# A change to a kernel

A Trainium2 kernel in raw Bass. Each change is traced through the code before it is run; then its result is given, and at the end why.

## The inputs

From the reference program:

~~~python
kernel_name = 'mk_decoder_preln_d1_seqx_r4_7b2e3e'
~~~

The reference program's inputs, by name, type and shape:

~~~text
x: float32 [4, 512, 512]
ctx_512: float32 [4, 1601, 128]
L0_attn_wq: float32 [512, 512]
L0_attn_bq: float32 [512]
L0_attn_wk: float32 [512, 512]
L0_attn_bk: float32 [512]
L0_attn_wv: float32 [512, 512]
L0_attn_bv: float32 [512]
L0_attn_wo: float32 [512, 512]
L0_attn_bo: float32 [512]
L0_xattn_Wq: float32 [512, 512]
L0_xattn_Wkv_expand: float32 [1024, 128]
L0_xattn_Wout: float32 [512, 512]
L0_ffn_proj1: float32 [2048, 512]
L0_ffn_proj1_bias: float32 [2048]
L0_ffn_proj2: float32 [512, 2048]
L0_ffn_proj2_bias: float32 [512]
L0_ffn_gate_w: float32 [512, 8]
~~~

## The kernel

This version passes the check below. Parts that the changes do not touch are left out, as marked.

~~~python
from contextlib import ExitStack
import concourse.bass as bass
from concourse import mybir
F32 = mybir.dt.float32
F32R = mybir.dt.float32r
BF16 = mybir.dt.bfloat16
ALU = mybir.AluOpType
ACT = mybir.ActivationFunctionType
AX = mybir.AxisListType
P = 128
BATCH = 4
SEQ = 512
DIM = 512
HEAD = 32
LATENT = 128
HIDDEN = 2048
KT = DIM // P
GROUPS = 4
HPG = 4
SELF, CROSS = 0, 1
WQ, WK, WV, WO = range(4)
WKV2, WO2, WQ2 = 0, 1, 2
CTX_SLICE = 2
CHUNKS = HIDDEN // P
CHUNK = 2 * DIM
CHUNK_ORDER = [6, 7, 4, 5, 0, 1, 2, 3] + list(range(8, CHUNKS))
STACK = 3 * HEAD
SCALE = float(HEAD) ** -0.5
EPS = 1e-5
MASKED = -1e30
EARLY = 6
FIRST_UPS = 4
CHUNKS_AHEAD = EARLY - FIRST_UPS
SMALL = 5
DMA = 16
UNITS = 2 * BATCH * GROUPS
FIRST_CROSS = BATCH * GROUPS
# ... lines 38 to 61 stand in the diff
    return [(first + (i + 0.5) * step, item) for i, item in enumerate(items)]
def pe_order(u):
    b, g = divmod(u, GROUPS)
# ... lines 65 to 78 stand in the diff
        work += spread([("up", i, k) for i in range(2) for k in range(KT)], 1.0, 13.0)
    work.append((body + 2.0, "sums", 0, 0))
    fill = []
    if u + 3 < UNITS:
        work += spread([("Q", u + 3, k) for k in range(KT)], *places["q"])
        fill = [("K", u + 3, k) for k in range(pieces_of("K", u + 3))]
    rest = []
    if g == 0:
        for what, t in (("Wo", 0), ("xT", 0), ("xT", 1), ("Wo", 1), ("xT", 2), ("xT", 3), ("Wo", 2), ("Wo", 3)):
# ... lines 88 to 93 left out
    if rest:
        work += spread(fill, *places["k"])
        work += spread(rest[:-TAIL], places["rest"], body)
        fill = rest[-TAIL:]
# ... lines 98 to 100 left out
    work = sorted((item if len(item) == 4 else (item[0], *item[1]) for item in work), key=lambda item: item[0])
    at = {item[1:]: n for n, item in enumerate(work)}
    assert [item[2] for item in work if item[1] == "values"] == list(range(KT))
# ... lines 104 to 106 left out
def pieces_of(what, which):
    cross = which >= BATCH if what == "V" else layer_of(which) == CROSS
# ... lines 109 to 111 left out
    if what in ("Q", "K"):
# ... lines 113 to 120 left out
PROLOGUE = [("xT", 0, t) for t in range(KT)] + [("Q", 0), ("K", 0), ("V", 0, 0), ("V", 0, 1), ("Q", 1), ("K", 1),
                                                ("V", 0, 2), ("V", 0, 3), ("Q", 2), ("K", 2)]
EPILOGUE = [("Wo", LAST, t) for t in range(KT)]
PE_ORDER = [pe_order(u) for u in range(UNITS)]
def act_order(u):
    places = PLACES[layer_of(u)]
    work = []
    for place, what, which, piece in PE_ORDER[u]:
        _, _, last = use_of(u, what, which, piece)
        if what in ("scores", "turn"):
            work.append((place, what, which))
        elif last and what in ("Q", "K", "xT"):
# ... lines 133 to 139 stand in the diff
    work = []
    for place, what, which, piece in PE_ORDER[u]:
        _, _, last = use_of(u, what, which, piece)
        if what == "max":
            work.append((place, what, which))
        elif what == "sums":
            work.append((place + 0.2, "divide", 0))
        elif last:
            work.append((place + (0.9 if what in ("Q", "K", "xT") else 0.3), what, which))
# ... lines 149 to 152 left out
    return sorted(work, key=lambda item: item[0])
ACT_ORDER = [act_order(u) for u in range(UNITS)]
DVE_ORDER = [dve_order(u) for u in range(UNITS)]
def bank_uses():
# ... lines 157 to 160 left out
    high = PROLOGUE + [use_of(u, *item[1:], 0)[0] for u in range(UNITS) for item in ACT_ORDER[u]
                       if use_of(u, *item[1:], 0)[0] is not None]
    high = [name for name in high if name[0] in ("xT", "Q", "K")]
    assert len(full) == len(done) == len(set(full)) and set(full) == set(done)
    return full, {n: i for i, n in enumerate(full)}, {n: i for i, n in enumerate(done)}, {n: i + 1 for i, n in enumerate(high)}
USES, FULL, DONE, HIGHS = bank_uses()
BANK = {name: GENERAL[n % 2] for n, name in enumerate(USES)}
def decoder_layer(nc, x, ctxT, wT, bq, bk, bv, bo, wq2T, wkv2T, wo2T, p1T, b1, p2T, b2, out, scratch):
# ... lines 169 to 171 left out
    with ctx:
        def sem(name):
            return ctx.enter_context(nc.semaphore(name))
        def sb(name, shape, dt, scope=ctx):
            return scope.enter_context(nc.sbuf_tensor(name, shape, dt))
        x_res = sb("x_res", [P, BATCH * KT, DIM], F32)
        xTH = sb("xTH", [P, KT, SEQ], F32R)
        xTL = sb("xTL", [P, KT, SEQ], F32R)
        raw = sb("raw", [P, CHUNK], F32)
        ident = sb("ident", [P, P], F32)
# ... lines 182 to 188 stand in the diff
        rstd = sb("rstd", [P, KT], F32)
        mhalf = sb("mhalf", [P, KT], F32)
        spare = sb("spare", [P, 1], F32)
        epsc = sb("epsc", [P, KT], F32)
        b1c = sb("b1c", [P, CHUNKS], F32)
        bqc = sb("bqc", [P, GROUPS], F32)
        bkc = sb("bkc", [P, GROUPS], F32)
        m_cols = sb("m_cols", [P, KT, STACK + HPG], F32)
        attn = ExitStack()
        WH = sb("WH", [P, 4, KT, DIM], F32R, attn)
        stackQ = sb("stackQ", [P, 2, HPG, SEQ], F32R, attn)
        stackK = sb("stackK", [P, 2, HPG, SEQ], F32R, attn)
        WL = sb("WL", [P, 4, KT, DIM], F32R, attn)
        PT = sb("PT", [P, 8, SEQ], F32, attn)
# ... lines 203 to 205 left out
        V = sb("V", [P, KT, DIM], F32, attn)
        P_sum = sb("P_sum", [P, HPG, SEQ], F32, attn)
        attn.close()
        ffn = ExitStack()
        FH = sb("FH", [P, CHUNKS, CHUNK], F32R, ffn)
        FL = sb("FL", [P, CHUNKS, CHUNK], F32R, ffn)
# ... lines 212 to 221 left out
        PS = ctx.enter_context(nc.psum_tensor("PS", [P, 8, 512], F32))
        S_BANK, T_BANK, O_BANK, R_BANK, G_BANK = 0, 2, 4, 5, 6
# ... lines 224 to 229 left out
        consts = sem("consts")
        wH_ready = sem("wH_ready")
        w_ready = sem("w_ready")
        raw_loaded = [sem("raw_loaded0"), sem("raw_loaded1")]
        raw_high = sem("raw_high")
        raw_split = sem("raw_split")
# ... lines 236 to 242 left out
        g_full = sem("g_full")
# ... lines 244 to 247 left out
        m_copied = sem("m_copied")
        s_full = sem("s_full")
        s_done = sem("s_done")
# ... lines 251 to 256 stand in the diff
        o_done = sem("o_done")
        oH_done = sem("oH_done")
        oL_done = sem("oL_done")
        fw_loaded = [sem("fw_loaded0"), sem("fw_loaded1")]
# ... lines 261 to 286 left out
        def H(b, i):
            first = isinstance(b, int) and b == 0 and i < FIRST_UPS
            return PS[:, ACC_BANK + i if first else H_BANK + i % 2, :]
        def fraw(i):
            return (raw, raw2)[i % 2][:, :]
        def ctx_slice(j):
# ... lines 293 to 336 stand in the diff
        @block.sync
        def _(sp):
            sp.dma_start(x_res[:, 0:KT, :], x_t[0]).then_inc(x_loaded, DMA)
            for m, buf in ((WQ, PT[:, 0:4, :]), (WK, PT[:, 4:8, :]), (WV, V[:, :, :])):
                sp.dma_start(buf, wT[m].rearrange("(k p) n -> p k n", p=P)).then_inc(w_loaded[m], DMA)
            sp.wait_ge(w_ready, KT)
            sp.dma_start(PT[:, 0:4, :], wT[WO].rearrange("(k p) n -> p k n", p=P)).then_inc(w_loaded[WO], DMA)
            sp.dma_start(x_res[:, KT:BATCH * KT, :].rearrange("p (b t) n -> p b t n", b=BATCH - 1),
                         x.rearrange("b (t p) n -> p b t n", p=P)[:, 1:BATCH]).then_inc(x_rest_loaded, DMA)
            def store_parts(u, is_k):
                sp.wait_ge(g_done, DONE["QK"[is_k], u] + 1)
                for part in range(2):
                    sp.dma_start(scratch[int(is_k), u % 2, part],
                                 stage[:, 2 * is_k + part, :].bitcast(F32)).then_inc(stored[int(is_k)], DMA)
# ... lines 351 to 357 stand in the diff
                    sp.dma_start(stack[pair:pair + 2 * HEAD, par, :, :].bitcast(F32),
                                 scratch[is_k, par].rearrange("s r h n -> (s r) h n")).then_inc(stack_in[par], DMA)
                    sp.dma_start(stack[single:single + HEAD, par, :, :].bitcast(F32),
                                 scratch[is_k, par, 0]).then_inc(stack_in[par], DMA)
# ... lines 362 to 367 left out
            for u in range(UNITS):
                if u + 2 < UNITS:
                    load_stacks(u + 2)
                if u + 3 < UNITS:
                    store_parts(u + 3, False)
                    store_parts(u + 3, True)
            sp.wait_ge(g_full, FULL["Wo", LAST, KT - 1] + 1)
            sp.dma_start(b2_b[:, :], b2).then_inc(b2_loaded, DMA)
            for i in range(EARLY, CHUNKS):
                if i == EARLY + 1:
# ... lines 378 to 385 stand in the diff
                             x_res[:, bass.ds(b * KT, KT), :]).then_inc(out_stored, DMA)
            for t in range(KT):
                row = (BATCH - 1) * KT + t
                sp.wait_ge(y_done, row + 1)
                sp.dma_start(out_t[BATCH - 1, :, t, :], x_res[:, row, :]).then_inc(out_stored, DMA)
            sp.wait_ge(out_stored, DMA * (BATCH - 1 + KT))
        @block.gpsimd
        def _(pool):
# ... lines 394 to 421 stand in the diff
                pool.wait_ge(veps_done, b + 1)
                pool.tensor_tensor(rstd[:, :], veps[:, :], mhalf[:, :], ALU.pow).then_inc(rstd_done, 1)
            def add_bo(b, t):
                pool.wait_ge(xn_done, b * KT + (t + 1))
# ... lines 426 to 488 stand in the diff
                    root(b + 2)
                if g in (1, 2) and b < BATCH - 1:
                    for t in (0, 1):
                        add_bo(b + 1, 2 * (g - 1) + t)
            low_output(UNITS - 1)
            def ffn_norm(b):
                root(b + 2 * BATCH)
                for t in range(KT):
                    pool.wait_ge(xn_done, b * KT + (2 * BATCH * KT + t + 1))
                    tile = residual(b * KT + t)
                    pool.tensor_tensor(tile, tile, b2_b[:, :], ALU.add).then_inc(b2_added, 1)
            pool.wait_ge(b2_loaded, DMA)
            for t in range(KT):
                pool.wait_ge(xn_done, 2 * BATCH * KT + t + 1)
                pool.tensor_tensor(x_res[:, t, :], x_res[:, t, :], b2_b[:, :], ALU.add).then_inc(b2_added, 1)
# ... lines 504 to 506 left out
        def _(act):
            for dst, src in ((bqc[:, :], bq), (bkc[:, :], bk), (bv_b, bv), (bo_b, bo), (b1c[:, :], b1)):
                act.dma_start(dst, src).then_inc(small_loaded, DMA)
            def high_weight(m, buf):
                act.wait_ge(w_loaded[m], DMA)
                for k in range(KT):
                    nc.scalar.activation(WH[:, m, k, :], buf[:, k, :], ACT.Copy).then_inc(wH_ready, 1)
            def high_xT(b, t):
                name = "xT", b, t
                act.wait_ge(g_full, FULL[name] + 1)
                nc.scalar.activation(xTH[:, :, t * P:(t + 1) * P],
                                     G(name).rearrange("p (k n) -> p k n", k=KT), ACT.Copy).then_inc(g_high, 1)
            def high_QK(u, is_k):
                name = "QK"[is_k], u
                act.wait_ge(g_full, FULL[name] + 1)
                if u:
                    act.wait_ge(stored[int(is_k)], u * STORED)
                if layer_of(u) == SELF:
                    bias = (bkc if is_k else bqc)[:, u % GROUPS:u % GROUPS + 1]
                    nc.scalar.activation(stH[is_k], G(name), ACT.Identity, bias=bias).then_inc(g_high, 1)
                else:
                    nc.scalar.activation(stH[is_k], G(name), ACT.Copy).then_inc(g_high, 1)
            def high_output(u):
                b, g = divmod(u, GROUPS)
                act.wait_ge(o_done, u + 1)
                if g == 0 and b:
# ... lines 533 to 557 stand in the diff
                high_xT(0, t)
            high_weight(WK, PT[:, 4:8, :])
            act.wait_ge(small_loaded, DMA * SMALL)
            high_QK(0, False)
            high_weight(WV, V)
            high_QK(0, True)
            high_weight(WO, PT[:, 0:4, :])
            high_QK(1, False)
            high_QK(1, True)
            copy_max(0)
            high_QK(2, False)
            high_QK(2, True)
# ... lines 570 to 584 stand in the diff
                        high_xT(b + 1, which)
                    else:
                        high_QK(which, what == "K")
            def high_fT(b, t):
                act.wait_ge(f_full, b * KT + (t - (KT - 1)))
                nc.scalar.activation(xTH[:, :, t * P:(t + 1) * P],
                                     F(t).rearrange("p (k n) -> p k n", k=KT), ACT.Copy).then_inc(f_high, 1)
# ... lines 592 to 598 left out
            def high_chunk(i):
                act.wait_ge(fw_loaded[i % 2], DMA * 2 * ((i - EARLY) // 2 + 1))
                nc.scalar.activation(FH[:, CHUNK_ORDER[i], :], fraw(i), ACT.Copy).then_inc(fwH_ready, 1)
            for i in range(CHUNKS):
                if i == 2:
                    high_output(UNITS - 1)
                if i == FIRST_UPS:
                    act.wait_ge(g_full, FULL["Wo", LAST, KT - 1] + 1)
# ... lines 607 to 619 left out
        def _(pe):
# ... lines 621 to 628 left out
            def transpose_x(b, t):
# ... lines 630 to 632 left out
                for k in range(KT):
                    mm = nc.tensor.transpose(G(name)[:, k * P:(k + 1) * P], xn(b, t)[:, k * P:(k + 1) * P], ident[:, :])
                mm.then_inc(g_full, 1)
            def project_QK(u, is_k, pieces=range(KT)):
                name = "QK"[is_k], u
                b, g = divmod(u, GROUPS)
                cross = layer_of(u) == CROSS
                small = cross and is_k
                m = WQ2 if cross else WK if is_k else WQ
                cols = slice(g * P, (g + 1) * P)
# ... lines 643 to 655 left out
                for k in pieces:
                    mm = product(G(name), WH[:, m, k, cols], WL[:, m, k, cols], xTH[:, k, :], xTL[:, k, :],
# ... lines 658 to 660 left out
            def project_V(b, t, pieces=range(KT)):
# ... lines 662 to 665 left out
                if b >= BATCH:
                    at = ctx_slice(b - BATCH)
                    product(G(name), WH[:, WKV2, at, rows], WL[:, WKV2, at, rows],
                            WH[:, WKV2, 1, :], WL[:, WKV2, 1, :], True, True).then_inc(g_full, 1)
                    return
                for k in pieces:
                    mm = product(G(name), xTH[:, k, rows], xTL[:, k, rows], WH[:, WV, k, :], WL[:, WV, k, :],
                                 k == 0, k == KT - 1)
                if KT - 1 in pieces:
                    mm.then_inc(g_full, 1)
            def project_out(b, t, pieces=range(GROUPS)):
                name = "Wo", b, t
                rows = slice(t * P, (t + 1) * P)
                m = WO if b < BATCH else WO2
                if 0 in pieces:
# ... lines 681 to 684 left out
                        pe.wait_ge(oL_done, (b + 1) * GROUPS)
                for g in pieces:
                    mm = product(G(name), oTH[:, g, rows], oTL[:, g, rows], WH[:, m, g, :], WL[:, m, g, :],
# ... lines 688 to 727 stand in the diff
            def four_heads(dst, q0, lhs, rhs, first, last):
                for h in range(HPG):
                    mm = nc.tensor.matmul(PS[h * HEAD:(h + 1) * HEAD, dst, q0:SEQ], lhs(h), rhs(h),
                                          start=first, stop=last)
                return mm
            def weigh_values(u, k):
                b, g = divmod(u, GROUPS)
                if g == 0:
# ... lines 736 to 742 stand in the diff
                if k < KT - 1:
# ... lines 744 to 750 stand in the diff
            def transpose_f(b, t):
                if isinstance(b, int) and b == 1 and t < 2:
                    pe.wait_ge(g_done, DONE["Wo", LAST, KT - 1] + 1)
# ... lines 754 to 756 left out
                for k in range(KT):
                    mm = nc.tensor.transpose(F(t)[:, k * P:(k + 1) * P], xnf[:, t % 2, k * P:(k + 1) * P], ident[:, :])
                mm.then_inc(f_full, 1)
            def up(b, i, pieces=range(KT)):
                j = CHUNK_ORDER[i]
                first = isinstance(b, int) and b == 0
# ... lines 763 to 769 stand in the diff
                            pe.wait_ge(g_done, DONE["xT", 2 * BATCH, KT - 1] + 1)
# ... lines 771 to 777 stand in the diff
                    mm = product(H(b, i), FH[:, j, cols], FL[:, j, cols], xTH[:, k, :], xTL[:, k, :],
                                 k == 0, k == KT - 1)
                    if k == KT - 1:
                        mm.then_inc(h_full, 1)
            def down(b, i):
                j = CHUNK_ORDER[i]
# ... lines 784 to 786 left out
                elif i == 0:
                    pe.wait_ge(y_done, b * KT)
                for t in range(KT):
                    rows = slice(t * P, (t + 1) * P)
# ... lines 791 to 797 stand in the diff
            project_QK(0, False)
            pe.wait_ge(w_ready, 2 * KT)
            project_QK(0, True)
            pe.wait_ge(w_ready, 3 * KT)
            project_V(0, 0)
# ... lines 803 to 810 stand in the diff
            project_V(0, 3)
            project_QK(2, False)
            project_QK(2, True)
            for u in range(UNITS):
# ... lines 815 to 823 stand in the diff
                        sum_rows(u)
                    elif what == "turn":
                        transpose_max(which)
                    elif what in ("Q", "K"):
                        project_QK(which, what == "K", (piece,))
                    elif what == "V":
                        project_V(b + 1, which, (piece,))
                    elif what == "Wo":
# ... lines 832 to 859 left out
        def _(dve):
            def low_weight(m, buf, k):
                dve.wait_ge(wH_ready, m * KT + k + 1)
                nc.vector.tensor_tensor(WL[:, m, k, :], buf[:, k, :], WH[:, m, k, :].bitcast(F32),
                                        ALU.subtract).then_inc(w_ready, 1)
# ... lines 865 to 875 left out
            def normed(b, t, first_row):
                if t == 0:
                    dve.wait_ge(rstd_done, b + 1)
                if isinstance(b, int) and 0 < b <= 2 * BATCH and t >= 2:
                    dve.wait_ge(g_full, FULL["xT", b, t - 2] + 1)
# ... lines 881 to 887 stand in the diff
                name = "xT", b, t
                dve.wait_ge(g_high, HIGHS[name])
                nc.vector.tensor_tensor(xTL[:, :, t * P:(t + 1) * P], G(name).rearrange("p (k n) -> p k n", k=KT),
                                        xTH[:, :, t * P:(t + 1) * P].bitcast(F32), ALU.subtract).then_inc(g_done, 1)
            def low_QK(u, is_k):
                name = "QK"[is_k], u
                dve.wait_ge(g_high, HIGHS[name])
                if layer_of(u) == SELF:
                    bias = (bkc if is_k else bqc)[:, u % GROUPS:u % GROUPS + 1]
                    nc.vector.scalar_tensor_tensor(out=stL[is_k], in0=G(name), scalar=bias, in1=stH[is_k].bitcast(F32),
                                                   op0=ALU.add, op1=ALU.subtract).then_inc(g_done, 1)
                else:
                    nc.vector.tensor_tensor(stL[is_k], G(name), stH[is_k].bitcast(F32), ALU.subtract).then_inc(g_done, 1)
            def take_V(b, t):
                name = "V", b, t
                dve.wait_ge(g_full, FULL[name] + 1)
                if b < BATCH:
                    nc.vector.tensor_tensor(V[:, t, :], G(name), bv_b, ALU.add).then_inc(g_done, 1)
                else:
                    nc.vector.tensor_copy(V[:, t, :], G(name)).then_inc(g_done, 1)
            def add_residual(b, t):
                name = "Wo", b, t
                dve.wait_ge(g_full, FULL[name] + 1)
                if b < BATCH:
# ... lines 912 to 921 stand in the diff
                    dve.wait_ge(oL_done, u)
                nc.vector.reciprocal(oT[:, :], PS[:, R_BANK, :]).then_inc(r_done, 1)
                dve.wait_ge(r_done, u + 1)
                nc.vector.tensor_tensor(oT[:, :], PS[:, O_BANK, :], oT[:, :], ALU.mult).then_inc(o_done, 1)
            dve.wait_ge(x_loaded, DMA)
# ... lines 927 to 937 left out
            for k in range(KT):
                low_weight(WK, PT[:, 4:8, :], k)
            dve.wait_ge(small_loaded, DMA * SMALL)
            low_QK(0, False)
            for k in range(KT):
                low_weight(WV, V, k)
            low_QK(0, True)
            take_V(0, 0)
            take_V(0, 1)
# ... lines 947 to 955 stand in the diff
            low_QK(2, False)
            low_QK(2, True)
            for u in range(UNITS):
                b = u // GROUPS
                if u == 0:
                    dve.wait_ge(x_rest_loaded, DMA)
# ... lines 962 to 968 stand in the diff
                        normed(b + 1, which, row_of(b + 1))
                    elif what == "stats":
                        norm_stats(which, row_of(b + 2))
                    elif what == "moments":
                        norm_aggregate(b + 2)
                    elif what == "xT":
                        low_xT(b + 1, which)
                    elif what == "V":
# ... lines 977 to 981 left out
            def low_chunk(i):
                dve.wait_ge(fwH_ready, i + 1 - EARLY)
                j = CHUNK_ORDER[i]
                nc.vector.tensor_tensor(FL[:, j, :], fraw(i), FH[:, j, :].bitcast(F32),
                                        ALU.subtract).then_inc(fw_ready, 1)
# ... lines 987 to 1032 left out
def kernel(**inputs):
# ... lines 1034 to 1042 left out
    heads = np.arange(DIM).reshape(GROUPS, HPG, HEAD).transpose(0, 2, 1).reshape(-1)
# ... lines 1044 to 1071 left out
~~~

## The check

Each version is built for the chip and then run in the instruction-level simulator with its race detector on. The run must end, and the outputs must be finite and agree with the reference within bounds. A version can fail by a data race, a semaphore race, a deadlock, NaN or inf, wrong values, a read of memory that it has not written, or a refusal by the build. The simulator fills memory that was never written with NaN and refuses most reads of bytes that still belong to an earlier tile.

## Change 1, to the kernel above

~~~diff
--- before.py
+++ after.py
@@ -38,24 +38,43 @@
 LAST = 2 * BATCH - 1
 STACKED = 4 * DMA
 STORED = 2 * DMA
-ADDS = 2 * HPG
-TILES = HPG * KT
 def layer_of(u):
     return CROSS if u >= FIRST_CROSS else SELF
 def queries(u, k):
     return k * P if layer_of(u) == CROSS else 0
 def keys(u, q):
     return (q + 1) * P if layer_of(u) == CROSS else SEQ
+T_FILLS = {SELF: [(k, h, 1) for k in range(KT) for h in range(HPG)],
+           CROSS: [(k, h, heads) for k, heads in ((0, 1), (1, 1), (2, 2), (3, 4)) for h in range(0, HPG, heads)]}
+S_FILLS = {SELF: [(q, h, 1) for h in range(HPG) for q in range(KT)],
+           CROSS: [(q, h, heads) for q, heads in ((0, 4), (1, 2), (2, 1), (3, 1)) for h in range(0, HPG, heads)]}
+def fills_before(u):
+    cross = max(u - FIRST_CROSS, 0)
+    return (u - cross) * len(T_FILLS[SELF]) + cross * len(T_FILLS[CROSS])
+def fills_until(u, k, h):
+    return fills_before(u) + 1 + [k == a and first <= h < first + heads
+                                  for a, first, heads in T_FILLS[layer_of(u)]].index(True)
+ADD_HEADS = {SELF: 1, CROSS: 2}
+def masks_until(u, k):
+    return KT * (u - FIRST_CROSS) + k + 1
+def adds_before(u):
+    cross = max(u - FIRST_CROSS, 0)
+    return (u - cross) * 2 * HPG + cross * (HPG + HPG // ADD_HEADS[CROSS])
+def adds_until(u, k, h):
+    return adds_before(u) + (h + 1 if k == 1 else HPG + h // ADD_HEADS[layer_of(u)] + 1)
 GENERAL = [6, 7]
 T_BANKS = [2, 3]
 TAIL = 1
+FIRST_RAW = 12
+CHUNK_PLACES = [(25, (10.0, 12.0)), (26, (10.0, 12.0)), (28, (7.0, 10.0)), (28, (16.0, 20.0)), (29, (10.0, 12.0)),
+                (30, (10.0, 12.0))]
 PLACES = {
     SELF: dict(body=(31.0, 17.5, 17.5, 28.5), scores=((0.0, 0.6), (2.6, 0.7), (5.8, 0.9), (9.6, 0.8)),
                values=((6.1, 6.2, 10.3, 14.0), (6.1, 6.2, 10.2, 13.7), (6.1, 6.2, 10.2, 13.7), (6.1, 6.2, 13.9, 14.0)),
-               max_first=4.4, q=(0.2, 5.3), k=(4.4, 9.0), rest=8.4, output=5.2, raw=(4.0, 8.0, 12.0, 15.0)),
+               max_first=4.4, q=(0.2, 5.3), k=(4.4, 9.0), rest=8.4, output=5.2),
     CROSS: dict(body=(22.5, 11.5, 11.5, 14.5), scores=((0.0, 0.6), (2.4, 0.6), (5.6, 0.9), (9.0, 0.6)),
                 values=((4.6, 5.7, 9.8, 12.3), (4.6, 5.7, 9.8, 12.3), (4.6, 5.7, 9.8, 12.3), (4.6, 5.7, 12.2, 12.3)),
-                max_first=4.2, q=(0.2, 4.2), k=(4.2, 6.0), rest=7.7, output=3.6, raw=(2.8, 7.0, 10.0, 12.0)),
+                max_first=4.2, q=(0.2, 4.2), k=(4.2, 6.0), rest=7.7, output=3.6),
 }
 def spread(items, first, last):
     step = (last - first) / max(len(items), 1)
@@ -65,14 +84,14 @@
     places = PLACES[layer_of(u)]
     body = places["body"][g]
     work = []
-    for j in range(TILES):
-        first, step = places["scores"][j // HPG]
-        work.append((first + j % HPG * step, "scores", j, 0))
+    for j, (k, h, _) in enumerate(T_FILLS[layer_of(u)]):
+        first, step = places["scores"][k]
+        work.append((first + h * step, "scores", j, 0))
     work += [(place, "values", k, 0) for k, place in enumerate(places["values"][g])]
     if u + 1 < UNITS:
         first, last = places["max_first"], body
-        sizes = [keys(u + 1, j % KT) + P for j in range(TILES)]
-        for j in range(TILES):
+        sizes = [heads * (keys(u + 1, q) + P) for q, _, heads in S_FILLS[layer_of(u + 1)]]
+        for j in range(len(sizes)):
             work.append((first + (last - first) * sum(sizes[:j]) / sum(sizes[:-1]), "max", j, 0))
         work.append((body + 1.0, "turn", u + 1, 0))
     else:
@@ -133,7 +152,6 @@
             work.append((place + 0.2, what, which))
     if u:
         work.append((places["output"], "output", u - 1))
-    work += [(places["raw"][i], "raw", i) for i in range(4)]
     return sorted(work, key=lambda item: item[0])
 def dve_order(u):
     b, g = divmod(u, GROUPS)
@@ -182,7 +200,6 @@
         ones = sb("ones", [P, HEAD], F32)
         identb = sb("identb", [P, P], BF16)
         mask_qk = sb("mask_qk", [P, P], BF16)
-        mask_kq = sb("mask_kq", [P, P], BF16)
         stats = sb("stats", [P, KT, 6], F32)
         mv = sb("mv", [P, KT, 2], F32)
         veps = sb("veps", [P, KT], F32)
@@ -251,6 +268,7 @@
         t_full = sem("t_full")
         p_ready = sem("p_ready")
         p_used = sem("p_used")
+        p_masked = sem("p_masked")
         p_added = sem("p_added")
         zeroed = sem("zeroed")
         r_done = sem("r_done")
@@ -293,44 +311,36 @@
             return CTX_SLICE + j % 2
         def half(n):
             return raw[:, n % 2 * DIM:n % 2 * DIM + DIM]
-        def chunk_loads(i, buf):
-            j = CHUNK_ORDER[i]
-            return [(buf[:, 0:DIM].rearrange("p (k n) -> p k n", k=KT),
-                     p1T.rearrange("(k p) n -> p k n", p=P)[:, :, j * P:(j + 1) * P]),
-                    (buf[:, DIM:CHUNK], p2T[j * P:(j + 1) * P, :])]
+        def chunk_sources(j):
+            return [(KT, p1T.rearrange("(k p) n -> p k n", p=P)[:, :, j * P:(j + 1) * P]), (None, p2T[j * P:(j + 1) * P, :])]
+        def pieces(buf, split):
+            return buf.rearrange("p (k n) -> p k n", k=split) if split else buf
+        Q_LAST, K_LAST = ("Q", FIRST_CROSS - 1), ("K", FIRST_CROSS - 1)
         RAW = []
+        def weight(unit, place, src, m, k, last):
+            RAW.append((unit, place, None, src, WH[:, m, k, :], WL[:, m, k, :], last))
         for k in range(KT):
-            RAW.append((12, [wq2T[k * P:(k + 1) * P, :]], (WQ2, k), ("V", BATCH - 1, KT - 1)))
+            weight(FIRST_RAW, (0.7, 2.0, 12.0, 14.0)[k], wq2T[k * P:(k + 1) * P, :], WQ2, k, ("V", BATCH - 1, KT - 1))
         for k in range(2):
-            RAW.append((13, [wkv2T[:, k * DIM:(k + 1) * DIM]], (WKV2, k), ("Q", FIRST_CROSS - 1)))
+            weight(FIRST_RAW, (20.0, 22.5)[k], wkv2T[:, k * DIM:(k + 1) * DIM], WKV2, k, Q_LAST)
         CTX = {0: len(RAW)}
-        RAW.append((13, [ctxT[0, :, 0:SEQ]], (WKV2, ctx_slice(0)), ("Q", FIRST_CROSS - 1)))
+        weight(FIRST_RAW, 29.0, ctxT[0, :, 0:SEQ], WKV2, ctx_slice(0), Q_LAST)
         for k in range(KT):
-            RAW.append((14 + k // 2, [wo2T[k * P:(k + 1) * P, :]], (WO2, k), ("K", FIRST_CROSS - 1)))
+            weight(FIRST_RAW + max(k, 1), (10.0, 14.0, 14.0, 14.0)[k], wo2T[k * P:(k + 1) * P, :], WO2, k, K_LAST)
         for j in range(1, BATCH):
             CTX[j] = len(RAW)
-            last = ("Q", FIRST_CROSS - 1) if j < 2 else ("K", FIRST_CROSS + 4 * (j - 2) + 3)
-            RAW.append((FIRST_CROSS + 4 * (j - 1), [ctxT[j, :, 0:SEQ]], (WKV2, ctx_slice(j)), last))
+            weight(FIRST_CROSS + 4 * (j - 1), 10.0, ctxT[j, :, 0:SEQ], WKV2, ctx_slice(j),
+                   Q_LAST if j < 2 else ("K", FIRST_CROSS + 4 * (j - 2) + 3))
         FIRST_CHUNK = len(RAW)
         for i in range(EARLY):
-            last = (("Wo", BATCH - 1, KT - 1), ("Q", UNITS - 1), ("K", UNITS - 1))[i // 2]
-            RAW.append((4 * LAST + i // 2, [src for _, src in chunk_loads(i, raw)], CHUNK_ORDER[i], last))
+            j = CHUNK_ORDER[i]
+            for h, (split, src) in enumerate(chunk_sources(j)):
+                unit, places = CHUNK_PLACES[i]
+                cols = slice(h * DIM, (h + 1) * DIM)
+                RAW.append((unit, places[h], split, src, FH[:, j, cols], FL[:, j, cols],
+                            (("Wo", BATCH - 1, KT - 1), ("Q", UNITS - 1), ("K", UNITS - 1))[i // 2]))
         RAW_TOTAL = len(RAW)
-        def is_chunk(n):
-            return n >= FIRST_CHUNK
-        def raw_from(n):
-            return raw[:, :] if is_chunk(n) else half(n)
-        def raw_to(n):
-            place = RAW[n][2]
-            if is_chunk(n):
-                return FH[:, place, :], FL[:, place, :]
-            return WH[:, place[0], place[1], :], WL[:, place[0], place[1], :]
-        def raw_parts(n):
-            if is_chunk(n):
-                return [(h, *part) for h, part in enumerate(chunk_loads(n - FIRST_CHUNK, raw))]
-            return [(n % 2, half(n), RAW[n][1][0])]
-        def raw_arrived(n, h):
-            return DMA * sum(part[0] == h for i in range(n + 1) for part in raw_parts(i))
+        assert RAW == sorted(RAW, key=lambda entry: entry[:2])
         def raws_of(u):
             return [n for n in range(RAW_TOTAL) if RAW[n][0] == u]
         block = ctx.enter_context(nc.Block())
@@ -351,7 +361,7 @@
             def load_stacks(u):
                 par = u % 2
                 if u >= 2:
-                    sp.wait_ge(t_full, TILES * (u - 1))
+                    sp.wait_ge(t_full, fills_before(u - 1))
                 for is_k, stack in ((0, stackQ), (1, stackK)):
                     sp.wait_ge(stored[is_k], (u + 1) * STORED)
                     pair, single = (HEAD, 0) if is_k else (0, 2 * HEAD)
@@ -378,8 +388,8 @@
                     sp.wait_ge(raw_split, RAW_TOTAL)
                 elif i > EARLY + 1:
                     sp.wait_ge(fw_ready, i - 1 - EARLY)
-                for dst, src in chunk_loads(i, fraw(i)):
-                    sp.dma_start(dst, src).then_inc(fw_loaded[i % 2], DMA)
+                for h, (split, src) in enumerate(chunk_sources(CHUNK_ORDER[i])):
+                    sp.dma_start(pieces(fraw(i)[:, h * DIM:(h + 1) * DIM], split), src).then_inc(fw_loaded[i % 2], DMA)
             with sp.Fori(0, BATCH - 1) as b:
                 sp.wait_ge(y_done, b * KT + KT)
                 sp.dma_start(out_t[bass.ds(b, 1)].rearrange("o p t n -> (o p) t n"),
@@ -394,28 +404,25 @@
             pool.memset(ident[:, :], 0.0).then_inc(consts, 1)
             pool.memset(identb[:, :], 0.0).then_inc(consts, 1)
             pool.memset(mask_qk[:, :], 0.0).then_inc(consts, 1)
-            pool.memset(mask_kq[:, :], 0.0).then_inc(consts, 1)
             pool.memset(mhalf[:, :], -0.5).then_inc(consts, 1)
             pool.memset(epsc[:, :], EPS).then_inc(consts, 1)
             pool.memset(ones[:, :], 1.0).then_inc(consts, 1)
+            pool.wait_ge(consts, 6)
+            pool.memset(m_cols[:, :, :], 0.0).then_inc(consts, 1)
             pool.wait_ge(consts, 7)
-            pool.memset(m_cols[:, :, :], 0.0).then_inc(consts, 1)
+            pool.memset(stackK[STACK:STACK + HPG, :, :, :].bitcast(F32), 0.0).then_inc(consts, 1)
             pool.wait_ge(consts, 8)
-            pool.memset(stackK[STACK:STACK + HPG, :, :, :].bitcast(F32), 0.0).then_inc(consts, 1)
-            pool.wait_ge(consts, 9)
             for par in range(2):
                 rows = stackK[STACK:STACK + HPG, par, :, :]
-                pool.wait_ge(consts, 9 + par)
+                pool.wait_ge(consts, 8 + par)
                 pool.affine_select(out=rows, in_=rows.bitcast(F32), compare_op=ALU.not_equal, fill=-1.0,
                                    base=0, pattern=[[-1, HPG], [0, SEQ]], channel_multiplier=1).then_inc(consts, 1)
-            pool.wait_ge(consts, 11)
+            pool.wait_ge(consts, 10)
             for t in (ident, identb):
                 pool.affine_select(out=t[:, :], in_=t[:, :], compare_op=ALU.not_equal, fill=1.0,
                                    base=0, pattern=[[-1, P]], channel_multiplier=1).then_inc(consts, 1)
             pool.affine_select(out=mask_qk[:, :], in_=mask_qk[:, :], compare_op=ALU.is_ge, fill=MASKED,
                                base=0, pattern=[[-1, P]], channel_multiplier=1).then_inc(consts, 1)
-            pool.affine_select(out=mask_kq[:, :], in_=mask_kq[:, :], compare_op=ALU.is_ge, fill=MASKED,
-                               base=0, pattern=[[1, P]], channel_multiplier=-1).then_inc(consts, 1)
             def root(b):
                 pool.wait_ge(mv_done, b * KT + KT)
                 pool.tensor_tensor(veps[:, :], mv[:, :, 1], epsc[:, :], ALU.add).then_inc(veps_done, 1)
@@ -426,63 +433,77 @@
                 tile = residual(b * KT + t)
                 pool.tensor_tensor(tile, tile, bo_b, ALU.add).then_inc(bo_added, 1)
             def load_raw(n):
-                freed = n if is_chunk(n) else n - 1
-                if freed > 0:
-                    pool.wait_ge(raw_split, freed)
-                for h, dst, src in raw_parts(n):
-                    pool.dma_start(dst, src).then_inc(raw_loaded[h], DMA)
+                if n >= 2:
+                    pool.wait_ge(raw_split, n - 1)
+                _, _, split, src, _, _, _ = RAW[n]
+                pool.dma_start(pieces(half(n), split), src).then_inc(raw_loaded[n % 2], DMA)
             def low_raw(n):
-                high, low = raw_to(n)
+                _, _, _, _, high, low, _ = RAW[n]
                 pool.wait_ge(raw_high, n + 1)
-                pool.tensor_tensor(low, raw_from(n), high.bitcast(F32), ALU.subtract).then_inc(raw_split, 1)
-                if n + 2 < FIRST_CHUNK:
+                pool.tensor_tensor(low, half(n), high.bitcast(F32), ALU.subtract).then_inc(raw_split, 1)
+                if n + 2 < RAW_TOTAL:
                     load_raw(n + 2)
-                elif FIRST_CHUNK - 1 <= n < RAW_TOTAL - 1:
-                    load_raw(n + 1)
             def low_output(u):
                 pool.wait_ge(oH_done, u + 1)
                 pool.tensor_tensor(oTL[:, u % GROUPS, :], oT[:, :], oTH[:, u % GROUPS, :].bitcast(F32),
                                    ALU.subtract).then_inc(oL_done, 1)
+            def mask_probabilities(u, k):
+                pool.wait_ge(p_ready, fills_until(u, k, HPG - 1))
+                slot, q0 = 4 * k % 8, queries(u, k)
+                block = PT[:, slot:slot + HPG, q0:q0 + P]
+                pool.affine_select(out=block, in_=block, compare_op=ALU.is_ge, fill=0.0, base=0,
+                                   pattern=[[0, HPG], [1, P]], channel_multiplier=-1).then_inc(p_masked, 1)
             def add_probabilities(u, k, h):
-                pool.wait_ge(p_ready, TILES * u + 4 * k + h + 1)
+                heads = ADD_HEADS[layer_of(u)] if k == 2 else 1
+                if layer_of(u) == CROSS:
+                    pool.wait_ge(p_masked, masks_until(u, k))
+                else:
+                    pool.wait_ge(p_ready, fills_until(u, k, h + heads - 1))
                 if k == 1:
                     if h == HPG - 1 and u:
                         pool.wait_ge(oL_done, u)
                     pool.tensor_tensor(P_sum[:, h, :], PT[:, h, :], PT[:, 4 + h, :], ALU.add).then_inc(p_added, 1)
                 else:
                     if h == 0:
-                        pool.wait_ge(p_added, ADDS * u + HPG)
+                        pool.wait_ge(p_added, adds_until(u, 1, HPG - 1))
                     q0 = queries(u, k)
-                    pool.tensor_tensor(P_sum[:, h, q0:SEQ], P_sum[:, h, q0:SEQ], PT[:, h, q0:SEQ],
-                                       ALU.add).then_inc(p_added, 1)
+                    sums = P_sum[:, h:h + heads, q0:SEQ]
+                    pool.tensor_tensor(sums, sums, PT[:, h:h + heads, q0:SEQ], ALU.add).then_inc(p_added, 1)
             root(0)
             pool.wait_ge(small_loaded, DMA * SMALL)
             for t in range(KT):
                 add_bo(0, t)
             for u in range(UNITS):
                 b, g = divmod(u, GROUPS)
-                if u == RAW[0][0]:
+                if u == FIRST_CROSS:
+                    pool.wait_ge(p_used, FIRST_CROSS * KT)
+                    pool.memset(PT[:, 4:8, 0:P], 0.0).then_inc(zeroed, 1)
+                    pool.wait_ge(zeroed, 1)
+                if u == FIRST_RAW:
+                    for n in raws_of(u)[:2]:
+                        low_raw(n)
+                cross = layer_of(u) == CROSS
+                if cross:
+                    mask_probabilities(u, 0)
+                    low_output(u - 1)
+                    mask_probabilities(u, 1)
+                for h in range(HPG):
+                    if u and h == 2 and not cross:
+                        low_output(u - 1)
+                    if h == 2 and cross:
+                        mask_probabilities(u, 2)
+                    add_probabilities(u, 1, h)
+                if cross:
+                    mask_probabilities(u, 3)
+                for h in range(0, HPG, ADD_HEADS[layer_of(u)]):
+                    add_probabilities(u, 2, h)
+                for n in raws_of(u)[2 if u == FIRST_RAW else 0:]:
+                    low_raw(n)
+                if u == FIRST_RAW - 1:
                     pool.wait_ge(g_done, DONE["V", BATCH - 1, KT - 1] + 1)
                     pool.wait_ge(bo_added, BATCH * KT)
                     load_raw(0)
                     load_raw(1)
-                if u == FIRST_CROSS:
-                    pool.wait_ge(p_used, FIRST_CROSS * KT)
-                    pool.memset(PT[:, 4:8, 0:P], 0.0).then_inc(zeroed, 1)
-                    pool.wait_ge(zeroed, 1)
-                raws = raws_of(u)
-                for n in raws[:1]:
-                    low_raw(n)
-                for h in range(HPG):
-                    if u and h == 2:
-                        low_output(u - 1)
-                    add_probabilities(u, 1, h)
-                for n in raws[1:2]:
-                    low_raw(n)
-                for h in range(HPG):
-                    add_probabilities(u, 2, h)
-                for n in raws[2:]:
-                    low_raw(n)
                 if u == 0:
                     root(1)
                 elif g == GROUPS - 1 and b < LAST:
@@ -533,25 +554,29 @@
                     act.wait_ge(g_full, FULL["Wo", b - 1, KT - 1] + 1)
                 nc.scalar.activation(oTH[:, g, :], oT[:, :], ACT.Copy).then_inc(oH_done, 1)
             def high_raw(n):
-                act.wait_ge(g_full, FULL[RAW[n][3]] + 1)
-                for h, _, _ in raw_parts(n):
-                    act.wait_ge(raw_loaded[h], raw_arrived(n, h))
-                nc.scalar.activation(raw_to(n)[0], raw_from(n), ACT.Copy).then_inc(raw_high, 1)
+                _, _, _, _, high, _, last = RAW[n]
+                act.wait_ge(g_full, FULL[last] + 1)
+                act.wait_ge(raw_loaded[n % 2], DMA * (n // 2 + 1))
+                nc.scalar.activation(high, half(n), ACT.Copy).then_inc(raw_high, 1)
             def copy_max(u):
                 act.wait_ge(m_full, u + 1)
                 rows = PS[STACK:STACK + HPG, S_BANK, :].unsqueeze(1).broadcast_to([HPG, 2, SEQ])
                 for h in (0, 2):
                     nc.scalar.activation(stackQ[STACK:STACK + HPG, u % 2, h:h + 2, :], rows, ACT.Copy).then_inc(m_copied, 1)
-            def exponentials(u, k, h):
+            def exponentials(u, i):
+                k, h, heads = T_FILLS[layer_of(u)][i]
                 if h == 0 and (u or k >= 2):
                     act.wait_ge(p_used, KT * u + k - 1)
                 if k == 2:
-                    act.wait_ge(p_added, ADDS * u + h + 1)
+                    act.wait_ge(p_added, adds_until(u, 1, h + heads - 1))
                 elif k == 0 and u:
-                    act.wait_ge(p_added, ADDS * (u - 1) + HPG + h + 1)
-                act.wait_ge(t_full, TILES * u + 4 * k + h + 1)
-                q0 = queries(u, k)
-                nc.scalar.activation(PT[:, (4 * k + h) % 8, q0:SEQ], PS[:, T_BANK + h % 2, q0:SEQ],
+                    act.wait_ge(p_added, adds_until(u - 1, 2, h + heads - 1))
+                n = fills_before(u) + i
+                act.wait_ge(t_full, n + 1)
+                q0, slot = queries(u, k), (4 * k + h) % 8
+                width = SEQ - q0
+                nc.scalar.activation(PT[:, slot:slot + heads, q0:SEQ],
+                                     PS[:, T_BANK + n % 2, 0:heads * width].rearrange("p (h n) -> p h n", h=heads),
                                      ACT.Exp, scale=SCALE).then_inc(p_ready, 1)
             high_weight(WQ, PT[:, 0:4, :])
             for t in range(KT):
@@ -570,15 +595,14 @@
             act.wait_ge(w_ready, 4 * KT)
             for u in range(UNITS):
                 b = u // GROUPS
-                raws = raws_of(u)
-                for _, what, which in ACT_ORDER[u]:
+                raws = [(RAW[n][1], "raw", n) for n in raws_of(u)]
+                for _, what, which in sorted(ACT_ORDER[u] + raws, key=lambda item: item[0]):
                     if what == "scores":
-                        exponentials(u, which // HPG, which % HPG)
+                        exponentials(u, which)
                     elif what == "output":
                         high_output(which)
                     elif what == "raw":
-                        if which < len(raws):
-                            high_raw(raws[which])
+                        high_raw(which)
                     elif what == "turn":
                         copy_max(which)
                     elif what == "xT":
@@ -688,40 +712,45 @@
                                  g == 0, g == GROUPS - 1)
                 if GROUPS - 1 in pieces:
                     mm.then_inc(g_full, 1)
-            def scores_for_max(u, h, q):
+            def scores_for_max(u, i):
                 par = u % 2
-                if h == 0 and q == 0:
+                q, h, heads = S_FILLS[layer_of(u)][i]
+                m = fills_before(u) + i
+                if i == 0:
                     pe.wait_ge(stack_in[par], STACKED * (u // 2 + 1))
-                if u or h or q >= 2:
-                    pe.wait_ge(s_done, TILES * u + 4 * h + q - 1)
-                if h == 0 and q == 0 and u:
+                if m >= 2:
+                    pe.wait_ge(s_done, m - 1)
+                if i == 0 and u:
                     pe.wait_ge(m_copied, 2 * u)
                 n = keys(u, q)
-                dst = PS[:, S_BANK + q % 2, :]
+                dst = PS[:, S_BANK + m % 2, 0:heads * n].rearrange("p (h n) -> p h n", h=heads)
                 cross = layer_of(u) == CROSS
-                mm = nc.tensor.matmul(dst[:, 0:n], stackQ[0:STACK, par, h, q * P:(q + 1) * P],
-                                      stackK[0:STACK, par, h, 0:n], start=True, stop=not cross)
+                for a in range(heads):
+                    mm = nc.tensor.matmul(dst[:, a, :], stackQ[0:STACK, par, h + a, q * P:(q + 1) * P],
+                                          stackK[0:STACK, par, h + a, 0:n], start=a == 0, stop=not cross)
                 if cross:
-                    mm = nc.tensor.matmul(dst[:, n - P:n], identb[:, :], mask_qk[:, :], start=False, stop=True)
+                    mm = nc.tensor.matmul(dst[:, :, n - P:n], identb[:, :],
+                                          mask_qk[:, :].unsqueeze(1).broadcast_to([P, heads, P]), start=False, stop=True)
                 mm.then_inc(s_full, 1)
-            def scores(u, k, h):
+            def scores(u, i):
                 par = u % 2
+                k, h, heads = T_FILLS[layer_of(u)][i]
+                m = fills_before(u) + i
                 if k == 0 and h == 0:
                     pe.wait_ge(m_copied, 2 * u + 1)
                 if k == 0 and h == 2:
                     pe.wait_ge(m_copied, 2 * u + 2)
-                if u or k or h >= 2:
-                    pe.wait_ge(p_ready, TILES * u + 4 * k + h - 1)
+                if m >= 2:
+                    pe.wait_ge(p_ready, m - 1)
                 q0 = queries(u, k)
-                dst = PS[:, T_BANK + h % 2, :]
-                cross = layer_of(u) == CROSS
-                mm = nc.tensor.matmul(dst[:, q0:SEQ], stackK[0:STACK + HPG, par, h, k * P:(k + 1) * P],
-                                      stackQ[0:STACK + HPG, par, h, q0:SEQ], start=True, stop=not cross)
-                if cross:
-                    mm = nc.tensor.matmul(dst[:, q0:q0 + P], identb[:, :], mask_kq[:, :], start=False, stop=True)
+                n = SEQ - q0
+                dst = PS[:, T_BANK + m % 2, 0:heads * n].rearrange("p (h n) -> p h n", h=heads)
+                for a in range(heads):
+                    mm = nc.tensor.matmul(dst[:, a, :], stackK[0:STACK + HPG, par, h + a, k * P:(k + 1) * P],
+                                          stackQ[0:STACK + HPG, par, h + a, q0:SEQ], start=True, stop=True)
                 mm.then_inc(t_full, 1)
             def transpose_max(u):
-                pe.wait_ge(s_done, TILES * (u + 1))
+                pe.wait_ge(s_done, fills_before(u + 1))
                 for q in range(KT):
                     mm = nc.tensor.transpose(PS[0:STACK + HPG, S_BANK, q * P:(q + 1) * P], m_cols[:, q, :], ident[:, :])
                 mm.then_inc(m_full, 1)
@@ -736,7 +765,10 @@
                     pe.wait_ge(g_done, DONE["V", b, k] + 1)
                 if k == 0 and u:
                     pe.wait_ge(o_done, u)
-                pe.wait_ge(p_ready, TILES * u + 4 * k + 4)
+                if layer_of(u) == CROSS:
+                    pe.wait_ge(p_masked, masks_until(u, k))
+                else:
+                    pe.wait_ge(p_ready, fills_until(u, k, HPG - 1))
                 q0 = queries(u, k)
                 mm = four_heads(O_BANK, q0, lambda h: V[:, k, (g * HPG + h) * HEAD:(g * HPG + h + 1) * HEAD],
                                 lambda h: PT[:, (4 * k + h) % 8, q0:SEQ], k == 0, k == KT - 1)
@@ -744,7 +776,7 @@
                     mm.then_inc(p_used, 1)
             def sum_rows(u):
                 q0 = queries(u, KT - 1)
-                pe.wait_ge(p_added, ADDS * (u + 1))
+                pe.wait_ge(p_added, adds_before(u + 1))
                 four_heads(R_BANK, 0, lambda h: ones[:, :], lambda h: P_sum[:, h, :], True, False)
                 four_heads(R_BANK, q0, lambda h: ones[:, :], lambda h: PT[:, 4 + h, q0:SEQ],
                            False, True).then_inc(p_used, 1)
@@ -763,7 +795,7 @@
                 for k in pieces:
                     if k == 0:
                         if first and i < EARLY:
-                            pe.wait_ge(raw_split, FIRST_CHUNK + i + 1)
+                            pe.wait_ge(raw_split, FIRST_CHUNK + 2 * i + 2)
                         elif first:
                             pe.wait_ge(fw_ready, i + 1 - EARLY)
                         if first and i == 0:
@@ -771,7 +803,7 @@
                         if not first and i == 0:
                             pe.wait_ge(f_done, b * KT)
                         if first and i == 2:
-                            pe.wait_ge(p_ready, TILES * UNITS)
+                            pe.wait_ge(p_ready, fills_before(UNITS))
                         elif not (first and i < FIRST_UPS):
                             pe.wait_ge(h_gelu, b * CHUNKS + (i - 1))
                     cols = slice(k * P, (k + 1) * P)
@@ -791,7 +823,7 @@
                     mm = product(PS[:, ACC_BANK + t, :], hidH[:, i % 2, rows], hidL[:, i % 2, rows],
                                  FH[:, j, DIM:CHUNK], FL[:, j, DIM:CHUNK], i == 0, i == CHUNKS - 1)
                 mm.then_inc(h_used, 1)
-            pe.wait_ge(consts, 15)
+            pe.wait_ge(consts, 13)
             for t in range(KT):
                 transpose_x(0, t)
             pe.wait_ge(w_ready, KT)
@@ -803,8 +835,8 @@
             project_V(0, 1)
             project_QK(1, False)
             for h in range(HPG):
-                for q in range(KT):
-                    scores_for_max(0, h, q)
+                for i in range(KT * h, KT * h + KT):
+                    scores_for_max(0, i)
                 project_QK(1, True, (h,))
             transpose_max(0)
             project_V(0, 2)
@@ -815,9 +847,9 @@
                 b = u // GROUPS
                 for _, what, which, piece in PE_ORDER[u]:
                     if what == "scores":
-                        scores(u, which // HPG, which % HPG)
+                        scores(u, which)
                     elif what == "max":
-                        scores_for_max(u + 1, which // KT, which % KT)
+                        scores_for_max(u + 1, which)
                     elif what == "values":
                         weigh_values(u, which)
                     elif what == "sums":
@@ -881,7 +913,7 @@
                 if isinstance(b, int) and 0 < b <= 2 * BATCH and t == 0:
                     u = (b - 1) * GROUPS
                     dve.wait_ge(p_used, KT * u + 3)
-                    dve.wait_ge(p_added, ADDS * u + HPG + 2)
+                    dve.wait_ge(p_added, adds_until(u, 2, 1))
                 nc.vector.tensor_scalar(xn(b, t), residual(first_row + t), mv[:, t, 0:1], rstd[:, t:t + 1],
                                         ALU.subtract, ALU.mult).then_inc(xn_done, 1)
             def low_xT(b, t):
@@ -912,10 +944,14 @@
                     dve.wait_ge(bo_added, b * KT + (t + 1))
                 tile = residual(row_of(b) + t)
                 nc.vector.tensor_tensor(tile, tile, G(name), ALU.add).then_inc(g_done, 1)
-            def maximum(u, h, q):
-                dve.wait_ge(s_full, TILES * u + 4 * h + q + 1)
-                nc.vector.tensor_reduce(m_cols[:, q, STACK + h:STACK + h + 1],
-                                        PS[:, S_BANK + q % 2, 0:keys(u, q)], AX.X, ALU.max).then_inc(s_done, 1)
+            def maximum(u, i):
+                q, h, heads = S_FILLS[layer_of(u)][i]
+                m = fills_before(u) + i
+                n = keys(u, q)
+                dve.wait_ge(s_full, m + 1)
+                nc.vector.tensor_reduce(m_cols[:, q, STACK + h:STACK + h + heads],
+                                        PS[:, S_BANK + m % 2, 0:heads * n].rearrange("p (h n) -> p h n", h=heads),
+                                        AX.X, ALU.max).then_inc(s_done, 1)
             def divide(u):
                 dve.wait_ge(p_used, KT * (u + 1))
                 if u:
@@ -947,9 +983,8 @@
             for k in range(KT):
                 low_weight(WO, PT[:, 0:4, :], k)
             low_QK(1, False)
-            for h in range(HPG):
-                for q in range(KT):
-                    maximum(0, h, q)
+            for i in range(HPG * KT):
+                maximum(0, i)
             low_QK(1, True)
             take_V(0, 2)
             take_V(0, 3)
@@ -962,7 +997,7 @@
                     norm_moments(1, row_of(1))
                 for _, what, which in DVE_ORDER[u]:
                     if what == "max":
-                        maximum(u + 1, which // KT, which % KT)
+                        maximum(u + 1, which)
                     elif what == "divide":
                         divide(u)
                     elif what == "norm":
~~~

### Trace

1. Hunks in order.
- Tables T_FILLS, S_FILLS and counters fills_before/fills_until, masks_until, adds_before/adds_until replace TILES and ADDS.
- `pe_order` and `act_order` follow the tables; the "raw" places move into RAW.
- mask_kq goes; the semaphore p_masked comes.
- RAW becomes half-buffer entries (unit, place, split, src, high, low, last), with an assertion that it is sorted.
- sync: load_stacks waits on fills_before; chunk loads go by halves.
- gpsimd: the consts count drops to 13; load_raw and low_raw are rewritten; mask_probabilities is new on PT; add_probabilities takes two heads; the unit loop is reordered.
- scalar: high_raw and exponentials by fill.
- tensor: scores_for_max and scores put several heads in one bank; weigh_values waits p_masked; sum_rows waits adds_before.
- vector: maximum by fill, and a p_added threshold in normed.

2. Constants. The memsets are ident, identb, mask_qk, mhalf, epsc and ones, giving 6; m_cols gives 7, stackK 8, two row selects 10, ident and identb 12, mask_qk 13. `pe.wait_ge(consts, 13)` agrees, as do the inner waits of 6, 7, 8, `8 + par` and 10.

3. RAW order. The keys run (12, 0.7), (12, 2.0), (12, 12.0), (12, 14.0), (12, 20.0), (12, 22.5), (12, 29.0), then wo2T at (13, 10), (13, 14), (14, 14), (15, 14), ctxT at 16, 20 and 24, and chunks at 25, 26, 28, 28, 29, 30 with rising places. The assertion holds. There are 7 + 4 + 3 = 14 entries before FIRST_CHUNK and 12 after it, so `FIRST_CHUNK + 2 * i + 2` counts both halves of chunk i.

4. RAW buffer reuse. load_raw(n+2) follows low_raw(n) on Pool and waits `raw_split, n - 1` for its own index, that is n + 1 subtractions. high_raw waits `DMA * (n // 2 + 1)` on the parity semaphore, and one load per parity is in flight. In unit 12 the first two low_raw calls lead the Pool unit; their high_raw calls stand at 0.7 and 2.0 on ACT, so neither needs a sum from unit 12 that Pool has yet to make beyond the k = 0 exponentials, which wait on unit 11. This closes.

5. Score banks for the maximum, cross. q = 0 takes 4 heads × 128 columns = 512; q = 1 takes 2 × 256 = 512; q = 2 takes 384; q = 3 takes 512. Each fits a 2 KiB bank. Does `start=a == 0` spoil the later heads? The Trainium skill's PSUM page states that a matmul without first_mm overwrites where the bit is clear; the first head cleared the whole bank, so heads 1 to 3 overwrite and the mask matmul then accumulates onto the last 128 columns of each. Closed.

6. Transposed score banks. k = 2 takes 2 × 256, k = 3 takes 4 × 128, each head with start and stop. Clearing bits keeps data, and nothing accumulates afterwards. Closed. Both banks alternate by the global m, with p_ready ≥ m − 1 protecting fill m − 2.

7. The mask moves after the exponential. `base=0, pattern=[[0, HPG], [1, P]], channel_multiplier=-1` keeps local query ≥ key on the diagonal block, and PT is SBUF, so Pool may write it. affine_select replaces rather than multiplies, so large excluded values are discarded. Readers weigh_values and add_probabilities wait on p_masked; sum_rows follows weigh_values(u, 3) in the tensor queue (12.3 against 13.5 or more). The values are sound.

8. Self units. T_FILLS[SELF] has 16 entries in the old order, fills_before is 16u, adds_before is 8u. At unit 3, fills_until(3, 1, 2) = 48 + 7 = 55, the old `TILES * u + 4 * k + h + 1`. The ACT waits reduce to the old numbers. Units 0 to 15 proceed.

9. First cross unit, u = 16. fills_before(16) = 256; adds_before(16) = 128. T_FILLS[CROSS] is indices 0–3 for k = 0, 4–7 for k = 1, 8 for (2, 0, 2), 9 for (2, 2, 2), 10 for (3, 0, 4).
Pool runs the PT memset after p_used ≥ 64, then mask(16, 0) at p_ready ≥ 260, low_output(15), mask(16, 1) at p_ready ≥ 264. The k = 0 and k = 1 exponentials wait only on unit 15's sums and p_used, so these masks pass.

10. Pool's next loop is
`if h == 2 and cross: mask_probabilities(u, 2)` followed by `add_probabilities(u, 1, h)`.
At h = 0 and 1 the adds raise p_added to 129 and 130. At h = 2 the mask comes first. It waits `p_ready, fills_until(u, k, HPG - 1)`: head 3 of k = 2 lies in index 9, so the wait is 256 + 1 + 9 = 266.

11. Question: can p_ready reach 266 while p_added is 130? ACT's fill 9 has k = 2, h = 2, heads = 2 and runs `act.wait_ge(p_added, adds_until(u, 1, h + heads - 1))` = adds_until(16, 1, 3) = 128 + 4 = 132. Fill 8 needs only adds_until(16, 1, 1) = 130 and brings p_ready to 265. Fill 9 then needs 132.

12. Who supplies 131 and 132? Only `add_probabilities(u, 1, 2)` and `(u, 1, 3)`, both on Pool behind the mask. p_added has no other incrementer in the printed lines, and p_ready is raised only by the exponentials, issued in order on ACT. Pool waits at 265 for 266; ACT waits at 130 for 132. The cycle closes, with no dependence on timing.

13. Could the wait in the mask be met by an earlier surplus? p_ready counts one per fill, and 256 + 9 is its exact value there, so no surplus exists. The tensor engine then stops too, as weigh_values(16, 2) needs p_masked ≥ 3.

14. Weighing. Operands, masks, bank sizes and RAW counters held in the places traced. The Pool order in unit 16 puts the k = 2 mask ahead of two sums that the k = 2 exponentials need, so the run is expected to stop there on every schedule.

Verdict before the run: it deadlocks (chance of passing: 2 in 100).

### Result

The version deadlocked.

~~~text
DeadlockException: Deadlock detected!
simulate(): machine quiescent with 29 timeline(s) still parked — deadlock:
  Core 0: PL waits for ACT, ACT waits for PL.
  The program has branches, so an instruction said to be still to come may never run.
  Core 0: PL is stuck at I-1003 (TensorScalarAffineSelect, kernel.py:454): p_ready (Sem133) is 265 and must be >= 266. ACT I-2554 (Activation, kernel.py:578) would add 1, but comes 1 inst
~~~

## Trying a fix

Steps 10 to 12 found this. The message's Pool wait, `p_ready` at 265 for 266, is `mask_probabilities(16, 2)`; the ACT instruction that would raise it is fill 9, held for `p_added` 132. The mask must follow both remaining k = 1 sums.

~~~diff
--- before.py
+++ after.py
@@ -491,8 +491,7 @@
                     if u and h == 2 and not cross:
                         low_output(u - 1)
-                    if h == 2 and cross:
-                        mask_probabilities(u, 2)
                     add_probabilities(u, 1, h)
                 if cross:
+                    mask_probabilities(u, 2)
                     mask_probabilities(u, 3)
                 for h in range(0, HPG, ADD_HEADS[layer_of(u)]):
~~~

All four k = 1 sums now raise `p_added` to 132 before Pool waits for 266, so fill 9 can run. Masks keep their order, so `masks_until` holds. `mask_probabilities(u, 3)` needs fill 10, which waits on `p_used` from k = 1 and not on a k = 2 sum. The remaining risk is a second fault in cross units, which no run has yet completed, such as one in the places left out. Chance of passing: 88 in 100.

The patched version passed the check.

The pass confirms that the cycle is gone and that cross units complete; the patched version was not run on a chip. It cures the fault and adds no semaphore. The phrase "which no run has yet completed" is true only of the changed version: the kernel before it passed.

## Why change 1 failed

An in-order engine may not wait for a count whose producer waits for work queued behind that wait. The rule follows from program order on Pool and ACT. Before the change Pool had no mask on `PT`: on `p_ready` the k = 1 sums waited only for k = 1 exponentials, so Pool reached all four without k = 2.

A chip would be expected to hang as well (not run). The Trainium skill's PSUM page calls the ScalarE and GpSimdE queues strict FIFO, and its hang guide names an unsatisfiable set of semaphore waits as a cause of hangs.

The trace in hindsight. Steps 10 to 12 decided it, and they hold. Step 9's "wait only" leaves out `act.wait_ge(t_full, n + 1)`, which was met, since `p_ready` passed 264.

Recounted: 13 constants, 14 entries before `FIRST_CHUNK` and 12 after, the bank widths of 512 and 384 columns, 55 for `fills_until(3, 1, 2)`, and waits of 260 and 264 for the first two masks. All agree with the code.

The patched version differs from the failing one only in where the k = 2 mask stands, so its pass settles for the simulator the doubts closed in steps 2 to 8 on constants, RAW buffers, shared banks and masking. It settles nothing about a chip.

To carry over. When a wait is added or moved ahead of work on an in-order engine, or heads are grouped into one fill, compute the exact count the wait needs, then check whether any producer of that count itself waits, directly or through another engine, for work queued behind that wait.
